# A change to a kernel

A Trainium2 kernel in Tile. Each change is traced through the code before it is run; then its result is given, and at the end why.

## The inputs

From the reference program:

~~~python
kernel_name = 'mk_hybrid_d1_jaxref_r4_5baa11'
~~~

The reference program's inputs, by name, type and shape:

~~~text
L0_attn_a_x: float32 [1, 4096, 256]
L0_attn_a_Wi: float32 [256, 256]
L0_attn_a_bi: float32 [256]
L0_attn_a_Wf: float32 [256, 256]
L0_attn_a_bf: float32 [256]
L0_attn_a_Wo: float32 [256, 256]
L0_attn_a_bo: float32 [256]
L0_attn_a_Ws: float32 [256, 256]
L0_attn_a_bs: float32 [256]
L0_attn_a_gamma: float32 [256]
L0_attn_a_beta: float32 [256]
L0_attn_b_Wq: float32 [256, 256]
L0_attn_b_bq: float32 [256]
L0_attn_b_Wk: float32 [256, 256]
L0_attn_b_bk: float32 [256]
L0_attn_b_Wv: float32 [256, 256]
L0_attn_b_bv: float32 [256]
L0_attn_b_Wo: float32 [256, 256]
L0_attn_b_bo: float32 [256]
L0_ffn_W_r: float32 [256, 256]
L0_ffn_W_k: float32 [256, 256]
L0_ffn_W_v: float32 [256, 256]
L0_ffn_mu_r: float32 [256]
L0_ffn_mu_k: float32 [256]
~~~

## The kernel

This version passes the check below.

~~~python
from contextlib import ExitStack
import numpy as np
import concourse.bass as bass
import concourse.tile as tile
from concourse import mybir
from concourse.masks import make_identity
from concourse._compat import with_exitstack
F32 = mybir.dt.float32
F32R = mybir.dt.float32r
BF16 = mybir.dt.bfloat16
AF = mybir.ActivationFunctionType
ALU = mybir.AluOpType
AX = mybir.AxisListType
PSUM = bass.MemoryType.PSUM
DRAM = bass.MemoryType.DRAM
P = 128
T = 4096
D = 256
NB = 8
QB = 512
HB = 256
HD = 16
NG = 4
EPS = 1e-5
NEG = -3e38
RINGS = 6, 6
SETS = 2, 3
LEAD = 160
RATE = 1.25
FIRST = [0], [1, 2, 3], [4, 5, 6]
LAG = 8
VW = 16 * (HD + 1) + 15
@with_exitstack
def hybrid_kernel(ctx: ExitStack, tc: tile.TileContext, x, w_s4, w_ffn, w_att, cvec, rvec, out):
    nc = tc.nc
    consts = ctx.enter_context(tc.tile_pool(name="consts", bufs=1))
    dram = ctx.enter_context(tc.tile_pool(name="dram", bufs=1, space=DRAM))
    small = ctx.enter_context(tc.tile_pool(name="small", bufs=2))
    att = ctx.enter_context(tc.tile_pool(name="att", bufs=1))
    psum = ctx.enter_context(tc.tile_pool(name="psum", bufs=1, space=PSUM))
    BI, BF, BO, BS, MUR, MUK, BQ, BK = range(8)
    GAM, BET, BV, BOA = range(4)
    WI, WF, WO, WS = range(4)
    WR, WK, WV = range(3)
    AQ, AK, AV, AO = range(4)
    nh = QB // HB * NB
    nj = HB // P
    kd = [dram.tile([8, 2, 48, QB], F32, name=f"kd{b}") for b in range(NB)]
    qd = [dram.tile([8, 2, 48, QB], F32, name=f"qd{b}") for b in range(NB)]
    vd = [dram.tile([P, 4, VW], F32, name=f"vd{b}") for b in range(NB)]
    x2d = [dram.tile([P, nj, D], F32, name=f"x2d{h}") for h in range(nh)]
    od = [dram.tile([P, 4, D], F32, name=f"od{b}") for b in range(NB)]
    turns = {"st": FIRST[0], "mx": FIRST[1], "o": [7], "dense": [5, 6, 0, 3, 1, 4, 2]}
    taken = dict.fromkeys(turns, 0)
    def bank(who, shape, name):
        i = turns[who][taken[who] % len(turns[who])]
        taken[who] += 1
        return psum.tile(shape, F32, tag=f"b{i}", name=name)
    def set_turns(who, banks):
        turns[who], taken[who] = banks, 0
    ident = consts.tile([P, P], F32, name="ident")
    make_identity(nc, ident)
    cv = consts.tile([P, 8, 2], F32, name="cv")
    nc.scalar.dma_start(cv, cvec)
    rv = consts.tile([P, 4, D], F32, name="rv")
    hb = consts.tile([P, 3, 2], F32, name="hb")
    nc.vector.tensor_scalar(hb, cv[:, 0:3, :], 0.5, None, ALU.mult)
    omu = consts.tile([P, 2, 2], F32, name="omu")
    nc.vector.tensor_scalar(omu, cv[:, MUR:MUK + 1, :], -1.0, 1.0, ALU.mult, ALU.add)
    mhalf = consts.tile([P, 4], F32, name="mhalf")
    nc.gpsimd.memset(mhalf, -0.5)
    carry = [consts.tile([P, 2, 1], F32, name=f"carry{i}") for i in range(2)]
    for t in carry:
        nc.gpsimd.memset(t, 0.0)
    ident_bf = consts.tile([P, P], BF16, name="ident_bf")
    nc.vector.tensor_copy(ident_bf, ident)
    mask_bf = consts.tile([P, P], BF16, name="mask_bf")
    nc.gpsimd.memset(mask_bf, 0.0)
    nc.gpsimd.affine_select(mask_bf, mask_bf, [[-1, P]], ALU.is_ge, NEG, base=0, channel_multiplier=1)
    class Dense:
        def __init__(self, work, bufs):
            self.work, self.bufs = work, bufs
        def tile(self, shape, tag, name, dtype=F32):
            return self.work.tile(shape, dtype, tag=tag, bufs=self.bufs.get(tag, 1), name=name)
        def parts(self, tag, n):
            return self.tile([P, 2, 2, HB], tag, f"{tag}_{n}", F32R)
        def split_weights(self, pool, src, name, eng):
            hi = pool.tile([P, 2, D], F32R, name=f"{name}_hi")
            lo = pool.tile([P, 2, D], F32R, name=f"{name}_lo")
            raw = self.tile([P, 2, D], "u", f"{name}_raw")
            eng.dma_start(raw, src)
            nc.scalar.copy(hi, raw)
            nc.gpsimd.tensor_tensor(lo, raw, hi.bitcast(F32), ALU.subtract)
            return hi, lo
        def normalise(self, dst, src, n):
            mv = small.tile([P, nj, 2], F32, tag=f"mv{n[0]}", name=f"mv_{n}")
            for j in range(nj):
                st = small.tile([P, 6], F32, tag=f"st{n[0]}", name=f"st_{n}_{j}")
                nc.vector.bn_stats(st, src[:, j])
                nc.vector.bn_aggr(mv[:, j], st)
            rs = small.tile([P, nj], F32, tag=f"rs{n[0]}", name=f"rs_{n}")
            nc.gpsimd.tensor_scalar(rs, mv[:, :, 1], EPS, None, ALU.add)
            nc.gpsimd.tensor_tensor(rs, rs, mhalf[:, 0:nj], ALU.pow)
            nm = small.tile([P, nj], F32, tag=f"nm{n[0]}", name=f"nm_{n}")
            nc.vector.scalar_tensor_tensor(nm, mv[:, :, 0], -1.0, rs, ALU.mult, ALU.mult)
            for j in range(nj):
                nc.scalar.activation(dst[:, j], src[:, j], AF.Identity, bias=nm[:, j:j + 1], scale=rs[:, j:j + 1])
        def turn(self, src, n):
            ps = bank("dense", [P, 2, HB], f"tp_{n}")
            for c in range(2):
                for j in range(nj):
                    nc.tensor.transpose(ps[:, c, j * P:(j + 1) * P], src[:, j, c * P:(c + 1) * P], ident)
            return ps
        def split(self, t, src, eng):
            nc.scalar.copy(t[:, 0], src)
            eng.tensor_tensor(t[:, 1], src, t[:, 0].bitcast(F32), ALU.subtract)
        def turn_split(self, src, tag, n):
            t = self.parts(tag, n)
            self.split(t, self.turn(src, n), nc.vector)
            return t
        def project(self, w, t, n):
            ps = bank("dense", [P, 2, HB], f"pj_{n}")
            terms = [(a, b, c) for c in range(2) for a, b in ((0, 0), (1, 0), (0, 1))]
            for e in range(2):
                for i, (a, b, c) in enumerate(terms):
                    nc.tensor.matmul(ps[:, e], w[a][:, c, e * P:(e + 1) * P], t[:, b, c], start=(i == 0), stop=(i == 5))
            return ps
        def project_tok(self, t, w, n):
            ps = bank("dense", [P, nj, D], f"pt_{n}")
            terms = [(a, b, c) for c in range(2) for a, b in ((0, 0), (1, 0), (0, 1))]
            for j in range(nj):
                for k, (a, b, c) in enumerate(terms):
                    nc.tensor.matmul(ps[:, j], t[:, b, c, j * P:(j + 1) * P], w[a][:, c], start=(k == 0), stop=(k == 5))
            return ps
        def ffn(self, dst, src, which, w, n):
            u = self.tile([P, nj, D], "u", f"fu_{n}")
            self.normalise(u, src, f"f{n}")
            ut = self.tile([P, 2, HB + 1], "fut", f"fut_{n}")
            nc.gpsimd.tensor_copy(ut[:, :, 0:1], carry[which])
            nc.scalar.copy(ut[:, :, 1:HB + 1], self.turn(u, f"f{n}"))
            yield
            nc.gpsimd.tensor_copy(carry[which], ut[:, :, HB:HB + 1])
            mixed = {}
            for m in (1, 0):
                mx = self.tile([P, 2, HB], "mx", f"mx{m}_{n}")
                for c in range(2):
                    nc.scalar.activation(mx[:, c], ut[:, c, 0:HB], AF.Copy, scale=omu[:, m, c:c + 1])
                    nc.vector.scalar_tensor_tensor(mx[:, c], ut[:, c, 1:HB + 1], cv[:, MUR + m, c:c + 1], mx[:, c],
                                                   ALU.mult, ALU.add)
                mixed[m] = self.parts(f"mix{m}", n)
                self.split(mixed[m], mx, nc.gpsimd)
            ps = self.project(w[WK], mixed[1], f"k{n}")
            k = self.tile([P, 2, HB], "k", f"k_{n}")
            nc.scalar.activation(k, ps, AF.Relu)
            nc.vector.tensor_tensor(k, k, k, ALU.mult)
            ka = self.parts("ka", n)
            self.split(ka, k, nc.vector)
            yield
            ps = self.project_tok(mixed[0], w[WR], f"r{n}")
            r = self.tile([P, nj, D], "r", f"r_{n}")
            nc.scalar.activation(r, ps, AF.Tanh, scale=0.5)
            yield
            ps = self.project_tok(ka, w[WV], f"v{n}")
            nc.vector.scalar_tensor_tensor(r, r, 1.0, ps, ALU.add, ALU.mult)
            nc.vector.scalar_tensor_tensor(dst, r, 0.5, src, ALU.mult, ALU.add)
            yield
    def alternate(streams):
        streams = list(streams)
        while streams:
            for s in list(streams):
                try:
                    next(s)
                    yield
                except StopIteration:
                    streams.remove(s)
    ring, sets = [], []
    def add_tiles(pool, nring, nsets):
        for _ in range(nsets):
            i = add_tiles.sets
            add_tiles.sets += 1
            qs = [pool.tile([P, QB], F32R, name=f"q{i}{h}") for h in range(4)]
            for t in qs:
                nc.gpsimd.memset(t.bitcast(F32), 0.0)
            sets.append(qs)
        for _ in range(nring):
            i = add_tiles.ring
            add_tiles.ring += 1
            kt = pool.tile([P, 2, QB], F32R, name=f"kr{i}")
            nc.gpsimd.memset(kt.bitcast(F32), 0.0)
            nc.gpsimd.memset(kt[0:2].bitcast(F32), 1.0)
            nc.gpsimd.memset(kt[64:66].bitcast(F32), 1.0)
            ring.append((kt, pool.tile([P, 4, 83], F32, name=f"vr{i}")))
    add_tiles.sets = add_tiles.ring = 0
    mst = [att.tile([P, 4, 32], F32, name=f"mst{i}") for i in range(2)]
    units = [(g, b) for g in range(NG) for b in range(NB)]
    kv, qset = {}, {}
    pieces = {"n": 0}
    ready = {}
    state = {"lead": 0, "loaded": 0, "max": -1, "main": -1, "credit": 0.0, "fill": 0.0, "ahead": False}
    last_pe = [None]
    later = []
    def in_turn(ins):
        if last_pe[0] is not None:
            tc.add_manual_dep(ins.ins, last_pe[0].ins.name, mybir.DependencyInfo(
                mybir.DependencyClass.NoSync, mybir.DependencyReason.DATA), reason="in_turn")
        last_pe[0] = ins
    def load_ahead():
        while state["loaded"] < len(units):
            g, b = units[state["loaded"]]
            if b not in ready or not ring or not sets:
                return
            kt, v = kv[g, b] = ring.pop(0)
            for half in range(2):
                nc.sync.dma_start(kt[64 * half + 2:64 * half + 50].bitcast(F32),
                                  kd[b][2 * g:2 * g + 2, half].rearrange("a r t -> r a t"))
            qs = qset[g, b] = sets.pop(0)
            for h in range(4):
                r0 = 64 * (h % 2)
                nc.gpsimd.memset(qs[h][r0:r0 + 2].bitcast(F32), 0.0)
                nc.sync.dma_start(qs[h][r0 + 2:r0 + 50].bitcast(F32), qd[b][2 * g + h // 2, h % 2])
            nc.sync.dma_start(v, vd[b][:, :, 68 * g:68 * g + 83])
            state["loaded"] += 1
    def unit_max(g, b):
        n = f"{g}{b}"
        qs = qset[g, b]
        mp = small.tile([P, 16, 8], F32, tag="mp", name=f"mp{n}")
        for h in range(4):
            for j in range(4):
                q = qs[h][:, j * P:(j + 1) * P]
                for c in range(b + 1):
                    ps = bank("mx", [P, QB], f"mx{n}_{h}_{j}_{c}")
                    keys = kv[g, c][0][:, h // 2]
                    w = QB
                    if c < b:
                        in_turn(nc.tensor.matmul(ps, q, keys, start=True, stop=True))
                    else:
                        w = (j + 1) * P
                        w2 = max(w, 256)
                        in_turn(nc.tensor.matmul(ps[:, 0:w2], q, keys[:, 0:w2], start=True, stop=False))
                        in_turn(nc.tensor.matmul(ps[:, w - P:w], ident_bf, mask_bf, start=False, stop=True))
                    nc.vector.tensor_reduce(mp[:, 4 * j + h, c:c + 1], ps[:, 0:w], AX.X, ALU.max)
                    yield
        m = small.tile([P, 4, 4], F32, tag="m", name=f"m{n}")
        nc.vector.tensor_reduce(m.rearrange("p a b -> p (a b)"), mp[:, :, 0:b + 1], AX.X, ALU.max)
        ms = mst[units.index((g, b)) % 2]
        hi = small.tile([P, 4, 4], F32R, tag="mhi", name=f"mhi{n}")
        nc.vector.tensor_scalar(hi, m, -1.0, None, ALU.mult)
        nc.vector.tensor_copy(ms[:, :, 0:8:2], hi.bitcast(F32))
        nc.vector.scalar_tensor_tensor(ms[:, :, 1:8:2], m, -1.0, hi.bitcast(F32), ALU.mult, ALU.subtract)
        def finish():
            pt = bank("mx", [P, QB], f"mt{n}")
            for j in range(4):
                in_turn(nc.tensor.transpose(pt[0:32, j * P:(j + 1) * P], ms[:, j], ident))
            mr = small.tile([8, QB], F32R, tag="mr", bufs=1, name=f"mr{n}")
            nc.scalar.copy(mr, pt[0:8])
            for h in range(4):
                r0 = 64 * (h % 2)
                nc.sync.dma_start(qs[h][r0:r0 + 2].bitcast(F32), mr[2 * h:2 * h + 2].bitcast(F32))
        later.append([6, (g, b), finish])
    def all_max():
        for i, (g, b) in enumerate(units):
            while state["loaded"] <= i or (not state["ahead"] and pieces["n"] < ready[b] + LAG):
                yield False
            for _ in unit_max(g, b):
                yield True
            state["max"] = i
    stream = all_max()
    def search(n):
        for _ in range(n):
            more = next(stream, False)
            state["lead"] += more
            if not more:
                return False
        return True
    def pass_time(upto=None):
        for item in list(later):
            item[0] -= 1
            if item[0] <= 0 or item[1] == upto:
                later.remove(item)
                item[2]()
    fillers = []
    front_pools, back_pools = ExitStack(), ExitStack()
    late = {}
    def widen():
        if not late:
            front_pools.close()
            late["more"] = back_pools.enter_context(tc.tile_pool(name="more", bufs=1, reuse_waits="tile"))
            late["back"] = back_pools.enter_context(tc.tile_pool(name="back", bufs=1, reuse_waits="tile"))
            add_tiles(late["more"], RINGS[1], SETS[1])
            state["ahead"] = True
            set_turns("mx", [3, 4, 5, 6])
            set_turns("st", [0, 1, 2])
            load_ahead()
    def fill(n):
        for _ in range(n):
            while fillers:
                try:
                    if next(fillers[0]) is not False:
                        pieces["n"] += 1
                    break
                except StopIteration:
                    fillers.pop(0)
            if not fillers:
                widen()
                return
            load_ahead()
    def unit_main(i, search_rate, fill_rate):
        g, b = units[i]
        n = f"{g}{b}"
        qs = qset[g, b]
        o = bank("o", [P, QB], f"o{n}")
        nk = 4 * b + 4
        pend = None
        def values(i, kb, kj, q0, p):
            for h in range(4):
                in_turn(nc.tensor.matmul(o[32 * h:32 * h + 32, q0:], kv[g, kb][1][:, kj, 17 * h:17 * h + 32],
                                         p[:, h, q0:], start=(i == 0), stop=(i == nk - 1), tile_position=(0, 32 * h)))
        order = list(range(4 * b, nk)) + list(range(4 * b))
        for i, kt in enumerate(order):
            kb, kj = divmod(kt, 4)
            q0 = kj * P if kb == b else 0
            s0 = min(q0, 256)
            p = att.tile([P, 4, QB], F32, tag="p", bufs=3, name=f"p{n}_{kt}")
            for h in range(4):
                st = bank("st", [P, QB], f"s{n}_{kt}_{h}")
                in_turn(nc.tensor.matmul(st[:, s0:], kv[g, kb][0][:, h // 2, kj * P:(kj + 1) * P], qs[h][:, s0:],
                                         start=True, stop=True))
                state["lead"] -= 1
                state["credit"] += search_rate(4 * i + h)
                k = int(state["credit"])
                state["credit"] -= k
                search(k)
                state["fill"] += fill_rate(4 * i + h)
                k = int(state["fill"])
                state["fill"] -= k
                fill(k)
                pass_time()
                nc.scalar.activation(p[:, h, q0:], st[:, q0:], AF.Exp, scale=0.25)
            if kb == b:
                nc.gpsimd.affine_select(p[:, :, q0:q0 + P], p[:, :, q0:q0 + P], [[0, 4], [1, P]], ALU.is_ge, 0.0,
                                        base=0, channel_multiplier=-1)
            if pend is not None:
                values(*pend)
            pend = (i, kb, kj, q0, p)
        values(*pend)
        ot = att.tile([P, QB], F32, tag="ot", name=f"ot{n}")
        nc.scalar.copy(ot, o)
        def finish():
            pt = bank("mx", [P, 4, P], f"ott{n}")
            for j in range(4):
                in_turn(nc.tensor.transpose(pt[:, j], ot[:, j * P:(j + 1) * P], ident))
            ptv = pt.rearrange("p j (h w) -> p j h w", w=32)
            rc = small.tile([P, 4, 4], F32, tag="rc", name=f"rc{n}")
            nc.vector.reciprocal(rc, ptv[:, :, :, 16])
            oa = att.tile([P, 4, 64], F32, tag="oa", bufs=2, name=f"oa{n}")
            nc.vector.tensor_tensor(oa.rearrange("p j (h w) -> p j h w", w=16), ptv[:, :, :, 0:16],
                                    rc.unsqueeze(3).to_broadcast([P, 4, 4, 16]), ALU.mult)
            nc.sync.dma_start(od[b][:, :, 64 * g:64 * g + 64], oa)
            done.add((g, b))
        later.append([6, ("o", g, b), finish])
        sets.append(qset.pop((g, b)))
        if b == NB - 1:
            ring.extend(kv.pop((g, c)) for c in range(NB))
        load_ahead()
    done = set()
    fr = front_pools.enter_context(tc.tile_pool(name="front", bufs=1, reuse_waits="tile"))
    de = Dense(fr, {"x": 4, "hl": 2, "u": 2, "su": 3, "ut": 2, "y": 2, "x1": 2, "x2": 2, "fut": 2})
    ws4, wffn, watt = {}, {}, {}
    xs = {}
    def load_x(h):
        if h < nh:
            xs[h] = de.tile([P, nj, D], "x", f"x_{h}")
            nc.sync.dma_start(xs[h], x[h * HB:(h + 1) * HB].rearrange("(j p) d -> p j d", p=P))
    load_x(0)
    for i, nm, eng in ((WS, "ws", nc.sync), (WI, "wi", nc.scalar), (WF, "wf", nc.sync), (WO, "wo", nc.scalar)):
        ws4[i] = de.split_weights(fr, w_s4[:, i], nm, eng)
    nc.scalar.dma_start(rv, rvec.partition_broadcast(P))
    for h in (1, 2):
        load_x(h)
    for i, nm in ((WK, "wk"), (WR, "wr"), (WV, "wv")):
        wffn[i] = de.split_weights(consts, w_ffn[:, i], nm, nc.sync)
    for i, nm in ((AQ, "aq"), (AK, "ak"), (AV, "av")):
        watt[i] = de.split_weights(fr, w_att[:, i], nm, nc.sync)
    vstage = fr.tile([P, nj, VW], F32, name="vstage")
    nc.gpsimd.memset(vstage, 1.0)
    hlast = [None]
    x1s, x2s = {}, {}
    us, uts, ys = {}, {}, {}
    def enter(h):
        u = us[h] = de.tile([P, nj, D], "su", f"u_{h}")
        de.normalise(u, xs[h], f"a{h}")
        nc.gpsimd.tensor_tensor(xs[h], xs[h], rv[:, BET:BET + 1].to_broadcast([P, nj, D]), ALU.add)
        uts[h] = de.turn_split(u, "ut", f"a{h}")
        load_x(h + 3)
        yield
    def recur(h):
        ut = uts.pop(h)
        g = {}
        for i in (WS, WI, WF, WO):
            ps = de.project(ws4[i], ut, f"g{h}_{i}")
            g[i] = de.tile([P, 2, HB], "y" if i == WO else f"g{i}", f"g{i}_{h}")
            for e in range(2):
                if i == WS:
                    nc.scalar.activation(g[i][:, e], ps[:, e], AF.Tanh, bias=cv[:, BS, e:e + 1])
                else:
                    nc.scalar.activation(g[i][:, e], ps[:, e], AF.Tanh, bias=hb[:, i, e:e + 1], scale=0.5)
            if i == WI:
                nc.vector.scalar_tensor_tensor(g[WS], g[WI], 1.0, g[WS], ALU.add, ALU.mult)
            if i == WF:
                nc.gpsimd.tensor_scalar(g[WF], g[WF], 0.5, 0.5, ALU.mult, ALU.add)
                hs = de.tile([P, 2, HB], "h", f"h{h}")
                for e in range(2):
                    nc.vector.tensor_tensor_scan(hs[:, e], g[WF][:, e], g[WS][:, e],
                                                 0.0 if h == 0 else hlast[0][:, e], ALU.mult, ALU.add)
                hlast[0] = small.tile([P, 2, 1], F32, tag="hl", name=f"hl{h}")
                nc.gpsimd.tensor_copy(hlast[0], hs[:, :, HB - 1:HB])
            if i == WO:
                ys[h] = g[WO]
                nc.vector.scalar_tensor_tensor(ys[h], g[WO], 1.0, hs, ALU.add, ALU.mult)
            yield
    def leave(h):
        xt, u, y = xs.pop(h), us.pop(h), ys.pop(h)
        ps = bank("dense", [P, nj, D], f"zp_{h}")
        for j in range(nj):
            for c in range(2):
                nc.tensor.transpose(ps[:, j, c * P:(c + 1) * P], y[:, c, j * P:(j + 1) * P], ident)
        nc.vector.scalar_tensor_tensor(u, ps, 0.25, u, ALU.mult, ALU.add)
        de.normalise(u, u, f"z{h}")
        nc.gpsimd.tensor_tensor(u, u, rv[:, GAM:GAM + 1].to_broadcast([P, nj, D]), ALU.mult)
        x1s[h] = de.tile([P, nj, D], "x1", f"x1_{h}")
        nc.gpsimd.tensor_tensor(x1s[h], u, xt, ALU.add)
        yield
    def first_ffn(h):
        x2s[h] = de.tile([P, nj, D], "x2", f"x2_{h}")
        yield from de.ffn(x2s[h], x1s.pop(h), 0, wffn, f"1{h}")
        nc.sync.dma_start(x2d[h], x2s[h])
    def qkv(h):
        b, t0 = h // 2, HB * (h % 2)
        u = de.tile([P, nj, D], "u", f"u3_{h}")
        de.normalise(u, x2s.pop(h), f"c{h}")
        ut = de.turn_split(u, "u3t", f"c{h}")
        yield
        for w, bias, dst, isk in ((AK, BK, kd[b], True), (AQ, BQ, qd[b], False)):
            ps = de.project(watt[w], ut, f"qk{h}_{w}")
            for e in range(2):
                hl = de.tile([P, 2, HB], "hl", f"hl{h}_{e}_{w}", F32R)
                hi, lo = hl[:, 0], hl[:, 1]
                nc.scalar.activation(hi, ps[:, e], AF.Identity, bias=cv[:, bias, e:e + 1])
                nc.vector.scalar_tensor_tensor(lo, ps[:, e], cv[:, bias, e:e + 1], hi.bitcast(F32), ALU.add, ALU.subtract)
                for k, t in enumerate((hi, lo, hi) if isk else (hi, hi, lo)):
                    nc.sync.dma_start(
                        dst[4 * e:4 * e + 4, :, 16 * k:16 * k + 16, t0:t0 + HB].rearrange("a h r t -> (a h) r t"),
                        t.bitcast(F32))
            yield
        ps = de.project_tok(ut, watt[AV], f"v{h}")
        nc.vector.tensor_tensor(
            vstage[:, :, 0:272].rearrange("p j (h w) -> p j h w", w=17)[:, :, :, 0:16],
            ps.rearrange("p j (h w) -> p j h w", w=16),
            rv[:, BV].rearrange("p (h w) -> p h w", w=16).unsqueeze(1).to_broadcast([P, nj, 16, 16]), ALU.add)
        nc.sync.dma_start(vd[b][:, nj * (h % 2):nj * (h % 2) + nj], vstage)
        if h % 2:
            ready[b] = pieces["n"]
        yield
    def front():
        stages = (enter, recur, leave, first_ffn, qkv)
        for k in range(nh + len(stages) - 1):
            yield from alternate(stage(k - i) for i, stage in reversed(list(enumerate(stages))) if 0 <= k - i < nh)
    fillers.append(front())
    fill(20)
    for t in mst:
        nc.gpsimd.memset(t, 0.0)
    add_tiles(att, RINGS[0], SETS[0])
    while 0 not in ready:
        fill(1)
    fill(LAG)
    set_turns("dense", FIRST[2])
    def back(bk):
        wo = bk.split_weights(late["back"], w_att[:, AO], "ao", nc.sync)
        x3s = {}
        def project_out(h):
            b, j0 = h // 2, nj * (h % 2)
            oa = bk.tile([P, nj, D], "oa", f"boa{h}")
            nc.sync.dma_start(oa, od[b][:, j0:j0 + nj])
            x3 = x3s[h] = bk.tile([P, nj, D], "x", f"x3{h}")
            nc.sync.dma_start(x3, x2d[h])
            oat = bk.turn_split(oa, "oat", f"o{h}")
            nc.gpsimd.tensor_tensor(x3, x3, rv[:, BOA:BOA + 1].to_broadcast([P, nj, D]), ALU.add)
            yield
            ps = bk.project_tok(oat, wo, f"ao{h}")
            nc.vector.tensor_tensor(x3, ps, x3, ALU.add)
            yield
        def second_ffn(h):
            x3 = x3s.pop(h)
            yield from bk.ffn(x3, x3, 1, wffn, f"2{h}")
            nc.sync.dma_start(out[h * HB:(h + 1) * HB].rearrange("(j p) d -> p j d", p=P), x3)
        for h in range(nh):
            streams = [second_ffn(h - 1)] if h else []
            if (NG - 1, h // 2) in done:
                streams.append(project_out(h))
                yield from alternate(streams)
            else:
                yield from alternate(streams)
                while (NG - 1, h // 2) not in done:
                    yield False
                yield from project_out(h)
        yield from second_ffn(nh - 1)
    for i, (g, b) in enumerate(units):
        while state["max"] < i:
            if not search(1):
                fill(1)
            pass_time()
        pass_time((g, b))
        ns = 16 * (b + 1)
        if fillers and g == 0:
            goal = min(28 * (b + 3) + 14 * 4, 14 * nh + 8) - pieces["n"]
            rate = max(goal, 0) / ns
            left = 16 * (b + 2) / ns
            unit_main(i, lambda k: left, lambda k: rate)
        elif g == NG - 1:
            if b == 0:
                bk = Dense(late["back"], {"x": 2})
                set_turns("mx", [3, 4, 5])
                set_turns("dense", [6])
                fillers.append(back(bk))
            rate = 12 * 1.2 / ns
            unit_main(i, lambda k: RATE if state["lead"] < LEAD else 1.0, lambda k: rate)
        else:
            unit_main(i, lambda k: RATE if state["lead"] < LEAD else 1.0, lambda k: 0.0)
        state["main"] = i
    for item in list(later):
        item[2]()
    set_turns("dense", [6, 0, 1, 2, 3, 4, 5])
    while fillers:
        fill(1)
    back_pools.close()
def kernel(**inputs):
    import concourse.bacc as bacc
    from concourse.bass_utils import run_bass_kernel_spmd
    a = {k: np.asarray(v) for k, v in inputs.items()}
    def mat(w):
        return w.reshape(2, P, D).transpose(1, 0, 2)
    arrays = {
        "x": a["L0_attn_a_x"].reshape(T, D),
        "w_s4": np.stack([mat(a["L0_attn_a_" + n]) for n in ("Wi", "Wf", "Wo", "Ws")], 1),
        "w_ffn": np.stack([mat(a["L0_ffn_" + n].T) for n in ("W_r", "W_k", "W_v")], 1),
        "w_att": np.stack([mat(a["L0_attn_b_" + n].T) for n in ("Wq", "Wk", "Wv", "Wo")], 1),
        "cvec": np.stack([a[n].reshape(2, P).T for n in (
            "L0_attn_a_bi", "L0_attn_a_bf", "L0_attn_a_bo", "L0_attn_a_bs", "L0_ffn_mu_r", "L0_ffn_mu_k",
            "L0_attn_b_bq", "L0_attn_b_bk")], 1),
        "rvec": np.stack([a[n] for n in ("L0_attn_a_gamma", "L0_attn_a_beta", "L0_attn_b_bv", "L0_attn_b_bo")], 0),
    }
    nc = bacc.Bacc("TRN2", target_bir_lowering=False, num_devices=1)
    feed, args = {}, []
    for n, v in arrays.items():
        v = np.ascontiguousarray(v)
        feed[f"in_{n}_dram"] = v
        args.append(nc.dram_tensor(f"in_{n}_dram", v.shape, mybir.dt.from_np(v.dtype), kind="ExternalInput").ap())
    args.append(nc.dram_tensor("out_0_dram", (T, D), F32, kind="ExternalOutput").ap())
    with tile.TileContext(nc) as tc:
        hybrid_kernel(tc, *args)
    r = run_bass_kernel_spmd(nc, [feed], core_ids=[0])
    return r.results[0]["out_0_dram"].reshape(1, T, D)
~~~

## The check

Each version is built for the chip and then run in the instruction-level simulator with its race detector on. The run must end, and the outputs must be finite and agree with the reference within bounds. A version can fail by a data race, a semaphore race, a deadlock, NaN or inf, wrong values, a read of memory that it has not written, or a refusal by the build. The simulator fills memory that was never written with NaN and refuses most reads of bytes that still belong to an earlier tile. Tile gives a tile its slot at its first write; tiles of one tag take their slots in the order in which the code first writes them, while other ready work may be reordered; a deadlock over slots is found when the kernel is built.

## Change 1, to the kernel above

~~~diff
--- before.py
+++ after.py
@@ -27,7 +27,7 @@
 SETS = 2, 3
 LEAD = 160
 RATE = 1.25
-FIRST = [0], [1, 2, 3], [4, 5, 6]
+FIRST = [0, 1], [2], [3, 4, 5, 6]
 LAG = 8
 VW = 16 * (HD + 1) + 15
 @with_exitstack
@@ -163,16 +163,17 @@
             ps = self.project_tok(ka, w[WV], f"v{n}")
             nc.vector.scalar_tensor_tensor(r, r, 1.0, ps, ALU.add, ALU.mult)
             nc.vector.scalar_tensor_tensor(dst, r, 0.5, src, ALU.mult, ALU.add)
-            yield
-    def alternate(streams):
-        streams = list(streams)
-        while streams:
-            for s in list(streams):
-                try:
-                    next(s)
+    def in_periods(order, n):
+        running = {}
+        for k in range(n + max(d for _, d in order)):
+            for stage, d in order:
+                h = k - d
+                if 0 <= h < n:
+                    if (stage, h) not in running:
+                        running[stage, h] = stage(h)
+                    while next(running[stage, h], None) is False:
+                        yield False
                     yield
-                except StopIteration:
-                    streams.remove(s)
     ring, sets = [], []
     def add_tiles(pool, nring, nsets):
         for _ in range(nsets):
@@ -461,11 +462,8 @@
         if h % 2:
             ready[b] = pieces["n"]
         yield
-    def front():
-        stages = (enter, recur, leave, first_ffn, qkv)
-        for k in range(nh + len(stages) - 1):
-            yield from alternate(stage(k - i) for i, stage in reversed(list(enumerate(stages))) if 0 <= k - i < nh)
-    fillers.append(front())
+    E, R, L, F, Q = enter, recur, leave, first_ffn, qkv
+    fillers.append(in_periods([(R, 1), (F, 3), (Q, 4), (R, 1), (F, 3), (Q, 4), (R, 1), (F, 2), (Q, 4), (R, 1), (E, 0), (Q, 4), (L, 1), (F, 2)], nh))
     fill(20)
     for t in mst:
         nc.gpsimd.memset(t, 0.0)
@@ -479,6 +477,8 @@
         x3s = {}
         def project_out(h):
             b, j0 = h // 2, nj * (h % 2)
+            while (NG - 1, b) not in done:
+                yield False
             oa = bk.tile([P, nj, D], "oa", f"boa{h}")
             nc.sync.dma_start(oa, od[b][:, j0:j0 + nj])
             x3 = x3s[h] = bk.tile([P, nj, D], "x", f"x3{h}")
@@ -493,17 +493,8 @@
             x3 = x3s.pop(h)
             yield from bk.ffn(x3, x3, 1, wffn, f"2{h}")
             nc.sync.dma_start(out[h * HB:(h + 1) * HB].rearrange("(j p) d -> p j d", p=P), x3)
-        for h in range(nh):
-            streams = [second_ffn(h - 1)] if h else []
-            if (NG - 1, h // 2) in done:
-                streams.append(project_out(h))
-                yield from alternate(streams)
-            else:
-                yield from alternate(streams)
-                while (NG - 1, h // 2) not in done:
-                    yield False
-                yield from project_out(h)
-        yield from second_ffn(nh - 1)
+        O, F = project_out, second_ffn
+        return in_periods([(F, 1), (O, 0), (F, 1), (O, 0), (F, 1), (F, 0)], nh)
     for i, (g, b) in enumerate(units):
         while state["max"] < i:
             if not search(1):
~~~

### Trace

1. Hunks in order.
 - `FIRST`: st banks [0] to [0, 1], mx [1,2,3] to [2], dense (after the prologue) [4,5,6] to [3,4,5,6].
 - `ffn` loses its last `yield`; `alternate` goes and `in_periods(order, n)` comes.
 - `front` is replaced by a 14-entry period over `E, R, L, F, Q`. This moves `leave` from delay 2 to 1 and splits `first_ffn` over delays 2 and 3. Tags touched include x, su, ut, y, h, x1, x2, u, fut, mx, mix0/1, k, ka, r, u3t, hl.
 - `project_out` now waits on `done` itself.
 - `back` becomes a plain function that returns an `in_periods` generator over `second_ffn` and `project_out`.

2. Stage lengths against visits.
 - `recur` yields four times and (R, 1) occurs four times. `enter` and `leave` yield once each, with one entry each.
 - `qkv` yields 1 + 2 + 1 = 4, and (Q, 4) occurs four times; its last visit issues the `vd` store and sets `ready[b]`.
 - `ffn` now yields three times. Half h gets (F, 2) twice in period h+2 and (F, 3) twice in period h+3. The fourth `next` runs the last part and the `x2d` DMA, then returns None by the default. `None is False` is false, so one `yield` follows.
 - No stage is left with work undone: recur, enter, leave and qkv stop at a yield with no code after it.
 - Largest delay is 4, nh = 512//256*8 = 16, so k runs 0..19. Half 15 has its last Q visits at k=19.

3. Dictionary reads by hand.
 - k=0: only E(0), setting `us[0]`, `uts[0]`.
 - k=1: R(0) four times, with E(1) and L(0) after the fourth. `leave(0)` pops `ys[0]`, set by that fourth visit, and stores `x1s[0]`.
 - k=2: R(1) three times, then F(0), which pops `x1s[0]`; R(1), E(2), L(1), then F(0) again.
 - k=3: the two F(3-3=0) visits come before the (F, 2) visit that opens F(1).
 - k=4: Q(0) at index 2 pops `x2s[0]`, written at index 4 of k=3.
 - Last: F(15) ends at k=18, Q(15) runs at k=19. Every key exists before it is popped.

4. Could two `ffn` bodies overlap and spoil `carry[0]`? F(h) finishes at index 4 of period h+3 and F(h+1) opens at index 7. F(h)'s second visit, which holds `nc.gpsimd.tensor_copy(carry[which], ut[:, :, HB:HB + 1])`, ran in period h+2. The carry therefore passes half by half. The one-buffer tags mix0, mix1, k, ka and r also hold one half at a time. This closes.

5. Does a slot wait run in a circle after the moves?
 - x1 has 2 buffers. L(h) at k=h+1, index 12, takes the slot of x1(h-2), whose last read is F(h-2)'s fourth visit at k=h+1, index 4, earlier in the code.
 - x2(h) is first written in F's fourth visit, k=h+3, while x2(h-2) was last read in period h+2.
 - su has 3 buffers and at most two live halves. ut(h+1) comes at index 10, after R(h)'s projections at index 9 or before. y has 2 buffers and `leave` follows in the same period.
 - h has 1 buffer, and `hs` is read at R's fourth visit, before the next half's scan.

6. The x tag: `load_x(h + 3)` in E(h) takes the slot of x(h-1), whose last reader L(h-1) comes two entries later. Is that a deadlock? L(h-1) needs y(h-1), u(h-1), x(h-1) and an x1 slot, none of which needs x(h+3). The load may be held while that work proceeds, and x(h+3) is first read in E(h+3). There is no cycle, and the wait spans less code than in the old order, where `leave(h-1)` stood a period later.

7. PSUM banks. In the prologue, dense cycles over all of 0..6, but neither st nor mx is used before `set_turns("dense", FIRST[2])`: `fill` calls only `load_ahead`. After that st {0,1}, mx {2}, dense {3,4,5,6} and o {7} are disjoint. Each dense tile is written and evacuated inside one visit, so interleaving never leaves an open one.

8. Is one mx bank enough? `unit_max` writes `ps`, and `tensor_reduce(mp[...], ps[:, 0:w], ...)` reads it before the next `bank("mx")`. The two `finish` closures also consume their `pt` on the spot. `in_turn` orders the PE work in the same order as the tag's first writes, so for its bank the next matmul waits only for the earlier reads of it: a reduction, or the reads of `pt` in a `finish`. For st, the exp of one tile is emitted before the next matmul, and the `p` slot it needs is freed by `values` three key tiles back, already in the chain. Both close; the single bank costs time only.

9. `widen` in mid `unit_main`: a live `st` may sit in b0 or b1 when `set_turns("st", [0, 1, 2])` restarts at b0. The next `bank("st")` comes after the pending `nc.scalar.activation(p[:, h, q0:], st[:, q0:], ...)` in code, so its slot waits for that exp. Bank 2 passes from mx to st, and 3..6 from dense to mx, with all earlier tiles consumed in code. When `front_pools.close()` runs, all front visits are issued. The suspended generators have no access left.

10. Piece counts. The front still gives 14 per half, 224 in all, in line with `14 * nh + 8`. `fill(20)` stops inside k=3 (1 + 6 + 8 + 5). `ready[0]` is set at k=5, index 11, and reached by `while 0 not in ready`. For the last blocks `ready[b] + LAG` may exceed 224; then `fill` empties the list and `widen` sets `ahead`. Unit 6, lacking a ring slot, likewise runs `fill(1)` to `widen`. No endless loop results.

11. The back. `back(bk)` now runs `split_weights` at the call; `late["back"]` exists, since `bk` was built from it two lines before. Order per period: F(k-1), O(k), F(k-1), O(k), F(k-1), F(k). `project_out` has two real yields and two visits. `second_ffn(h)` has one visit in period h and three in h+1, so its fourth issues the output DMA. `x3s.pop(h)` at index 5 follows both O visits. F(15) gets its last three at k=16 = n + 1 - 1.

12. Back waits and buffers. `yield False` from `project_out` reaches `in_periods`, which yields False and retries; `fill` breaks without counting. The `od` load is thus traced after `done.add`, and so after the `od` writes of all groups of block b. After the units, `item[2]()` completes `done`, so the final drain ends. Tag x with 2 buffers holds x3(h-1) and x3(h); x3(h-2) was stored at index 4 of period h-1. `carry[1]` moves on at F(h)'s second visit, after F(h)'s first read it and before F(h+1) opens. Bank 6 alone suffices for dense, each tile being evacuated in its visit.

13. Names: `alternate` and `front()` have no remaining callers. `E, R, L, F, Q` clash with no other name in the function, and `O, F` are local to `back`. No new operand, shape or SBUF tile appears, so no new space is needed.

14. Weighing: no fault was found. The riskiest new access is `leave(h)` one period early, with its x1 slot; it closes by F(h-2)'s fourth visit at index 4 against L(h) at index 12. Next is the single mx bank, closed by the reduction right after each matmul. The forecast is a pass, with a small remainder for scheduler behaviour over slots.

Verdict before the run: it passes the check (chance of passing: 90 in 100).

### Result

The version passed the check.

## Why change 1 passed

A near version produced NaN or inf:

~~~text
NonfiniteError: x2d0_93 has 65536 nan elements, 100%
~~~

From that version to this one:

~~~diff
--- before.py
+++ after.py
@@ -28,5 +28,5 @@
 LEAD = 160
 RATE = 1.25
-FIRST = [0], [1, 2, 3], [4, 5, 6]
+FIRST = [0, 1], [2], [3, 4, 5, 6]
 LAG = 8
 VW = 16 * (HD + 1) + 15
@@ -164,5 +164,4 @@
             nc.vector.scalar_tensor_tensor(r, r, 1.0, ps, ALU.add, ALU.mult)
             nc.vector.scalar_tensor_tensor(dst, r, 0.5, src, ALU.mult, ALU.add)
-            yield
     def in_periods(order, n):
         running = {}
@@ -465,6 +464,5 @@
         yield
     E, R, L, F, Q = enter, recur, leave, first_ffn, qkv
-    fillers.append(in_periods([(R, 1), (F, 3), (Q, 4), (R, 1), (F, 3), (Q, 4), (R, 1), (E, 0), (Q, 4), (R, 1),
-                               (F, 2), (Q, 4), (L, 1), (F, 2)], nh))
+    fillers.append(in_periods([(R, 1), (F, 3), (Q, 4), (R, 1), (F, 3), (Q, 4), (R, 1), (F, 2), (Q, 4), (R, 1), (E, 0), (Q, 4), (L, 1), (F, 2)], nh))
     fill(20)
     for t in mst:
~~~

The easiest place to break is the match between the yields of `ffn` and the visits in the period. `in_periods` calls `next` a fixed number of times per half, retries after a `yield False` aside, and code behind the last reached yield is never issued. `first_ffn` has four visits, two `(F, 2)` and two `(F, 3)`. With the trailing `yield` deleted, `ffn` yields three times. The fourth `next` therefore runs the value projection, leaves `ffn`, and reaches `nc.sync.dma_start(x2d[h], x2s[h])`. `second_ffn` likewise has four visits and reaches its store to `out`.

The near version kept that `yield` with the same four visits. Its fourth `next` stopped just after `dst` was written, so no store to `x2d[h]` was ever issued. `qkv` still got `x2s[h]` from SBUF, so the front raised nothing. The message fits: `x2d0_93` is 128 x 2 x 256 = 65536 elements, 100% NaN, a DRAM tile never written. The access that met it is likely `nc.sync.dma_start(x3, x2d[h])` in `project_out`; the message does not name it.

In the kernel before the change, `alternate` ran every stream to `StopIteration`, so a trailing yield was harmless. The rule comes from the code; the fill with NaN comes from the check.

On a chip. No chip run of this version is shown, and a pass in the simulator leaves that open.

The trace in hindsight. The forecast was right. Step 2 decided it: it counts three yields in `ffn` against four visits and says the fourth `next` issues "the `x2d` DMA", the store that the near version lost; step 11 does the same for `out`. Step 10 is false in "For the last blocks `ready[b] + LAG` may exceed 224": only block 7 does, at 223 + 8 = 231, while block 6 gives 212 + 8 = 220. Step 10 is also false in "Unit 6, lacking a ring slot, likewise runs `fill(1)` to `widen`": the goal of unit 3 is 224 pieces and that of unit 4 is 232, so the front runs out and `widen` adds its ring tiles in the `unit_main` of unit 4 at the latest, before unit 6 needs one. Its conclusion, that no endless loop results, stands. In step 11 `bk` is built three lines before `back(bk)`, not two, which changes nothing. The other counts recompute: 14 per half, 224 in all, 15 visits before k=3. No step rested on left-out lines. The pass settles, for the checker, the doubts over the single mx bank and over `leave` one period early.

To carry over. When generators that were run to exhaustion come under a fixed schedule of visits, count each one's yields against its visits and check that code after the last yield, here a store to DRAM, is still reached.
